# A change to a kernel

A Trainium2 kernel in Tile. Each change is traced through the code before it is run; then its result is given, and at the end why.

## The reference

~~~python
import numpy as np
import jax
import jax.numpy as jnp
def _softmax(x, axis=-1):
    return jax.nn.softmax(x, axis=axis)
def _gelu(x):
    return jax.nn.gelu(x, approximate=True)
def _silu(x):
    return jax.nn.silu(x)
def _sigmoid(x):
    return jax.nn.sigmoid(x)
def _layernorm(x, axis=-1, eps=1e-05):
    m = jnp.mean(x, axis=axis, keepdims=True)
    v = jnp.var(x, axis=axis, keepdims=True)
    return (x - m) / jnp.sqrt(v + eps)
def _scatter_add(tgt, idx, src, axis=0):
    return tgt.at[idx].add(src)
def _segment_sum(src, seg, n):
    return jax.ops.segment_sum(src, seg, n)
kernel_name = 'mk_macaron_d1_jaxref_r4_e671de'
def setup_inputs(seed: int=0):
    np.random.seed(seed)
    _w = jnp.asarray
    def _L0_attn_setup():
        import jax, jax.numpy as jnp
        import numpy as np
        EMB, HEADS = (256, 16)
        S = EMB // HEADS
        key = jax.random.key(seed)
        ks = jax.random.split(key, 7)
        b, t = (2, 512)
        sc = 0.02
        return {'x': jax.random.normal(ks[0], (b, t, EMB), jnp.float32), 'W_down': jax.random.normal(ks[1], (EMB, EMB), jnp.float32) * sc, 'tokeys': jax.random.normal(ks[2], (HEADS, S, S), jnp.float32) * sc, 'toqueries': jax.random.normal(ks[3], (HEADS, S, S), jnp.float32) * sc, 'tovalues': jax.random.normal(ks[4], (HEADS, S, S), jnp.float32) * sc, 'W_unify': jax.random.normal(ks[5], (EMB, EMB), jnp.float32) * sc, 'b_unify': jax.random.normal(ks[6], (EMB,), jnp.float32) * sc}
    _L0_attn_in = _L0_attn_setup()
    def _L0_ffn_setup():
        import jax, jax.numpy as jnp
        import numpy as np
        E = 8
        C = 320
        D = 256
        H = 1024
        B, S = (4, 512)
        key = jax.random.key(seed)
        ks = jax.random.split(key, 12)
        sc = 0.02
        return {'input': jax.random.normal(ks[0], (B, S, D), jnp.float32), 'router_w': jax.random.normal(ks[1], (D, E), jnp.float32) * sc, 'router_b': jnp.zeros((E,), jnp.float32), 'w1': jax.random.normal(ks[2], (E, D, H), jnp.float32) * sc, 'b1': jnp.zeros((E, H), jnp.float32), 'w2': jax.random.normal(ks[3], (E, H, D), jnp.float32) * sc, 'b2': jnp.zeros((E, D), jnp.float32), 'ow1': jax.random.normal(ks[4], (D, H), jnp.float32) * sc, 'ob1': jnp.zeros((H,), jnp.float32), 'ow2': jax.random.normal(ks[5], (H, D), jnp.float32) * sc, 'ob2': jnp.zeros((D,), jnp.float32)}
    _L0_ffn_in = _L0_ffn_setup()
    _d = {'L0_attn_x': _L0_attn_in['x'], 'L0_attn_W_down': _L0_attn_in['W_down'], 'L0_attn_tokeys': _L0_attn_in['tokeys'], 'L0_attn_toqueries': _L0_attn_in['toqueries'], 'L0_attn_tovalues': _L0_attn_in['tovalues'], 'L0_attn_W_unify': _L0_attn_in['W_unify'], 'L0_attn_b_unify': _L0_attn_in['b_unify'], 'L0_ffn_router_w': _L0_ffn_in['router_w'], 'L0_ffn_router_b': _L0_ffn_in['router_b'], 'L0_ffn_w1': _L0_ffn_in['w1'], 'L0_ffn_b1': _L0_ffn_in['b1'], 'L0_ffn_w2': _L0_ffn_in['w2'], 'L0_ffn_b2': _L0_ffn_in['b2'], 'L0_ffn_ow1': _L0_ffn_in['ow1'], 'L0_ffn_ob1': _L0_ffn_in['ob1'], 'L0_ffn_ow2': _L0_ffn_in['ow2'], 'L0_ffn_ob2': _L0_ffn_in['ob2']}
    _x0 = _d['L0_attn_x']
    _d['L0_attn_x'] = jax.random.normal(jax.random.fold_in(jax.random.key(seed), 1), (8, 1024, 256), dtype=_x0.dtype)
    del _x0
    return _d
def reference(L0_attn_x, L0_attn_W_down, L0_attn_tokeys, L0_attn_toqueries, L0_attn_tovalues, L0_attn_W_unify, L0_attn_b_unify, L0_ffn_router_w, L0_ffn_router_b, L0_ffn_w1, L0_ffn_b1, L0_ffn_w2, L0_ffn_b2, L0_ffn_ow1, L0_ffn_ob1, L0_ffn_ow2, L0_ffn_ob2):
    def _L0_attn_ref(x, W_down, tokeys, toqueries, tovalues, W_unify, b_unify):
        import jax, jax.numpy as jnp
        import numpy as np
        EMB, HEADS = (256, 16)
        S = EMB // HEADS
        b, t, e = x.shape
        h, s = (HEADS, S)
        scale = s ** (-0.25)
        xd = (x @ W_down).reshape(b, t, h, s)
        keys = jnp.einsum('bthk,hik->bthi', xd, tokeys) * scale
        queries = jnp.einsum('bthk,hik->bthi', xd, toqueries) * scale
        values = jnp.einsum('bthk,hik->bthi', xd, tovalues)
        dot = jnp.einsum('bqhs,bkhs->bhqk', queries, keys)
        attn = jax.nn.softmax(dot, axis=-1)
        out = jnp.einsum('bhqk,bkhs->bqhs', attn, values).reshape(b, t, e)
        return out @ W_unify + b_unify
    def _L0_ffn_ref(input, router_w, router_b, w1, b1, w2, b2, ow1, ob1, ow2, ob2):
        import jax, jax.numpy as jnp
        import numpy as np
        E = 8
        C = 320
        D = 256
        H = 1024
        B, S = (4, 512)
        Bq, Sq, Dq = input.shape
        N = Bq * Sq
        xf = input.reshape(N, Dq)
        probs = jax.nn.softmax(xf @ router_w + router_b, axis=-1)
        eid = jnp.argmax(probs, axis=-1)
        onehot = jax.nn.one_hot(eid, E, dtype=xf.dtype)
        rank = (jnp.cumsum(onehot, axis=0)[jnp.arange(N), eid] - 1.0).astype(jnp.int32)
        valid = rank < C
        pos = jnp.where(valid, rank, 0)
        vmask = valid.astype(xf.dtype)[:, None]
        buf = jnp.zeros((E, C, Dq), xf.dtype).at[eid, pos].add(xf * vmask)
        h = jax.nn.relu(jnp.einsum('ecd,edh->ech', buf, w1) + b1[:, None, :])
        y = jnp.einsum('ech,ehd->ecd', h, w2) + b2[:, None, :]
        y_tok = y[eid, pos] * vmask
        yov = jax.nn.relu(xf @ ow1 + ob1) @ ow2 + ob2
        out = y_tok + yov * (1.0 - vmask)
        return out.reshape(Bq, Sq, Dq)
    x = L0_attn_x
    x = x + 0.5 * _L0_ffn_ref(_layernorm(x, axis=-1), L0_ffn_router_w, L0_ffn_router_b, L0_ffn_w1, L0_ffn_b1, L0_ffn_w2, L0_ffn_b2, L0_ffn_ow1, L0_ffn_ob1, L0_ffn_ow2, L0_ffn_ob2)
    x = x + _L0_attn_ref(_layernorm(x, axis=-1), L0_attn_W_down, L0_attn_tokeys, L0_attn_toqueries, L0_attn_tovalues, L0_attn_W_unify, L0_attn_b_unify)
    x = x + 0.5 * _L0_ffn_ref(_layernorm(x, axis=-1), L0_ffn_router_w, L0_ffn_router_b, L0_ffn_w1, L0_ffn_b1, L0_ffn_w2, L0_ffn_b2, L0_ffn_ow1, L0_ffn_ob1, L0_ffn_ow2, L0_ffn_ob2)
    return x
_drawn_inputs = setup_inputs
def setup_inputs(seed=0):
    import zlib
    import numpy as np
    out = dict(_drawn_inputs(seed))
    spreads = {'L0_ffn_router_b': (0.0, 0.1),
     'L0_ffn_b1': (0.0, 0.285),
     'L0_ffn_b2': (0.0, 0.1),
     'L0_ffn_ob1': (0.0, 0.1),
     'L0_ffn_ob2': (0.0, 0.1)}
    factors = {'L0_attn_W_down': 8.0,
     'L0_attn_tokeys': 8.0,
     'L0_attn_toqueries': 8.0,
     'L0_attn_tovalues': 8.0,
     'L0_attn_W_unify': 8.0,
     'L0_attn_b_unify': 7.205}
    for name, (base, spread) in spreads.items():
        noise = np.random.default_rng([zlib.crc32(name.encode()), seed]).standard_normal(out[name].shape)
        drawn = base * np.exp(spread * noise) if base else spread * noise
        out[name] = jnp.asarray(drawn.astype(out[name].dtype))
    for name, factor in factors.items():
        out[name] = (out[name] * factor).astype(out[name].dtype)
    return out
~~~

## The kernel

This version passes the check below. Parts that the changes do not touch are left out, as marked.

~~~python
# ... lines 1 to 5 stand in the diff
from concourse._compat import with_exitstack
from concourse.ap import dram_disjoint_views
from concourse.masks import make_identity
F32 = mybir.dt.float32
I32 = mybir.dt.int32
F32R = mybir.dt.float32r
AF = mybir.ActivationFunctionType
ALU = mybir.AluOpType
AX = mybir.AxisListType
P = 128
B, T, D = 8, 1024, 256
N = B * T
NT = N // P
TB = T // P
KC = D // P
E, CAP, H = 8, 320, 1024
MC = H // P
SLOTS = E * CAP
REST = N - CAP
SURE = N - SLOTS
ROWS = SLOTS + REST
WIDE = 512
TAIL = 448
HEADS, S = 16, 16
# ... lines 30 to 35 stand in the diff
    ctx: ExitStack, tc, x_in, w_down, bdq, bdk, bdv, wu, b_unify,
    router_w, router_b, w1, b1t, w2, b2, ow1, ob1t, ow2, ob2, out,
):
    nc = tc.nc
    PSUM, DRAM = bass.MemoryType.PSUM, bass.MemoryType.DRAM
# ... lines 41 to 54 stand in the diff
            yield
    xs = [const.tile([P, TB, D], F32, tag=f"x{b}", name=f"x{b}") for b in range(B)]
    def load_x(b, src=x_in):
        nc.sync.dma_start(out=xs[b], in_=src[b].rearrange("(t p) d -> p t d", p=P))
    for b in range(3):
        load_x(b)
    def xt(t):
        return xs[t // TB][:, t % TB, :]
    def load(name, src, shape, pool=const):
        t = pool.tile(shape, F32, tag=name, name=name)
        nc.scalar.dma_start(out=t, in_=src)
        return t
    rw_sb = load("rw", router_w.rearrange("(k p) e -> p k e", p=P), [P, KC, E])
    rb_sb = load("rb", router_b.partition_broadcast(P), [P, E])
    b1_sb = load("b1", b1t, [P, E * MC])
    ob1_sb = load("ob1", ob1t, [P, MC])
    ob2_sb = load("ob2", ob2.partition_broadcast(P), [P, D])
    nc.gpsimd.tensor_scalar(ob2_sb, ob2_sb, 0.5, None, ALU.mult)
    ident = const.tile([P, P], F32, tag="ident", name="ident")
# ... lines 74 to 77 left out
    with tc.tile_pool(name="setup", bufs=1) as once:
        before = once.tile([P, P], F32, tag="before", name="before")
# ... lines 80 to 85 left out
    first = const.tile([P, E], F32, tag="first", name="first")
# ... lines 87 to 91 left out
    bufs = [dram.tile([ROWS, W], F32, tag=f"buf{f}", name=f"buf{f}") for f in range(2)]
    after_first = dram.tile([N, D], F32, tag="after_first", name="after_first")
    ahead_of_last = dram.tile([N, D], F32, tag="ahead", name="ahead_of_last")
    def clear(f, zero):
        for at, end in ((0, SLOTS), (SLOTS + SURE, ROWS)):
            nc.sync.dma_start(
                out=bufs[f][at:end, :].rearrange("(p r) d -> p r d", r=20),
                in_=zero[: (end - at) // 20].unsqueeze(1).to_broadcast(
                    [(end - at) // 20, 20, W]
                ),
            )
    small = ctx.enter_context(tc.tile_pool(name="small", bufs=3))
    ARRAY, DVE, POOL = 0, 1, 2
# ... lines 105 to 135 left out
    def norm_stats(name, b, mean, rstd):
        for _ in norm_steps(name, b, mean, rstd):
            pass
    def normed(pool, tag, name, t, mean, rstd, on=None, numbered=False):
        xn = pool.tile([P, W if numbered else D], F32, tag=tag, name=name)
# ... lines 141 to 147 left out
    def transposed(pool, tag, name, rows):
        width = sum(n for _, n in rows)
        ps = big(f"pt_{name}").rearrange("p (k c) -> p k c", k=KC)
        at = 0
        for r, n in rows:
            for k in range(KC):
                nc.tensor.transpose(
                    ps[:, k, at : at + n], r[:n, k * P : (k + 1) * P], ident[:n, :n]
                )
            at += n
        to = pool.tile([P, KC, width], F32, tag=tag, name=name)
        nc.scalar.copy(to, ps[:, :, :width])
        return to
    class Sized:
        def __init__(self, pool, sizes, other):
            self.pool, self.sizes, self.other = pool, sizes, other
        def tile(self, shape, dtype, tag, name):
            if tag not in self.sizes:
# ... lines 166 to 173 stand in the diff
    sums = []
    for i in range(2):
        t = const.tile([P, 4 + TB, E], F32, tag=f"sums{i}", name=f"sums{i}")
        nc.gpsimd.memset(t, 0.0)
        sums.append(t)
    def sums_before(vec, whole, width):
        a, b = (t[:, :, :width] for t in sums)
        nc.vector.tensor_copy(a[:, 5:, :], whole[:, : TB - 1, :])
        for step in (1, 2, 4):
            vec.tensor_tensor(b[:, 4:, :], a[:, 4:, :], a[:, 4 - step : -step, :], ALU.add)
            a, b = b, a
        return a[:, 4:, :]
    class Layer:
        def __init__(self, f):
            self.f = f
            def kept(name, shape, dtype=F32):
                return const.tile(shape, dtype, tag=f"{name}{f}", name=f"{name}{f}")
            self.mean = kept("mean", [P, NT])
            self.rstd = kept("rstd", [P, NT])
            self.slot = kept("slot", [P, NT], I32)
            self.count = kept("count", [P, 1], I32)
            self.seen = kept("seen", [P, E], F32R)
            self.lost = kept("lost", [P, 1], F32R)
            nc.vector.memset(self.seen.bitcast(F32), 0.0)
            nc.vector.memset(self.lost.bitcast(F32), 0.0)
            self.views = dram_disjoint_views(bufs[f], NT)
            self.old = ahead_of_last if f else x_in.rearrange("b t d -> (b t) d")
            new = out.rearrange("b t d -> (b t) d") if f else after_first
            self.new = dram_disjoint_views(new, ROWS // P + E)
        def of(self, t):
            return self.mean[:, t : t + 1], self.rstd[:, t : t + 1]
        def places(self, b, logits, pool, bank, vec):
            f, r = self.f, f"{self.f}_{b}"
            def wide(name, dtype=F32):
                return pool.tile([P, TB, E], dtype, tag="wide", name=f"{name}{r}")
            def one(name, dtype=F32):
                return pool.tile([P, TB], dtype, tag="one", name=f"{name}{r}")
# ... lines 211 to 240 left out
            count = pool.tile([P, E], F32, tag="count", name=f"counted{r}")
# ... lines 242 to 267 left out
            count = pool.tile([P, 1], F32, tag="count", name=f"lost{r}")
            nc.vector.tensor_reduce(count, past.bitcast(F32), AX.X, ALU.add)
            vec.tensor_tensor(self.lost, self.lost.bitcast(F32), count, ALU.add)
            if b == B - 1:
                yield ARRAY
                ps = bank(f"count{f}")
                nc.tensor.matmul(
                    ps[:, :E], lhsT=ones_r, rhs=self.lost.to_broadcast([P, E]),
                    start=True, stop=True,
                )
                nc.vector.tensor_copy(self.count, ps[:, :1])
            yield POOL
        def at(self, t):
            return bass.IndirectOffsetOnAxis(ap=self.slot[:, t : t + 1], axis=0)
        def send(self, t, xn):
            nc.gpsimd.indirect_dma_start(
                out=self.views[t], out_offset=self.at(t), in_=xn, in_offset=None,
                bounds_check=ROWS - 1, oob_is_err=True,
# ... lines 286 to 292 stand in the diff
                for t in range(b * TB + 4 * q, b * TB + 4 * q + 4):
# ... lines 294 to 302 stand in the diff
                        nc.tensor.matmul(
                            pl[:, at : at + E],
                            lhsT=xnt[:, k, i * P : (i + 1) * P],
                            rhs=rw_sb[:, k, :],
                            start=(k == 0),
                            stop=(k == KC - 1),
                        )
            logits = pool.tile([P, TB, E], F32, tag="logits", name=f"logits{self.f}_{b}")
            nc.vector.tensor_tensor(
                logits,
                pl[:, : TB * E].rearrange("p (t e) -> p t e", e=E),
# ... lines 314 to 425 stand in the diff
                    nc.gpsimd.iota(
                        zero[:, D : D + 1].bitcast(I32), pattern=[[1, 1]], base=N,
                        channel_multiplier=1,
                    )
                    clear(0, zero)
# ... lines 431 to 474 stand in the diff
            for i in range(2):
# ... lines 476 to 501 stand in the diff
            [(kind, int(h)) for kind, h in order.split()] for order in (
                "s0 s1 m2 m3 s0 s1 m2 m3 s0 s1", "s2 s3 m0 m1 s2 s3 m0 m1 s2 s3"
            )
        ]
        ORDER_OF_LAST = [("s", h) for _ in range(3) for h in range(4)]
        def bank(name):
            return use.sc.tile([P, 512], F32, tag="sc", name=name)
        def bank_v(name):
            return use.pm.tile([P, 512], F32, tag="pm", name=name)
        vps, V = [], S + 1
        for i in range(2):
            vp = kept.tile([P, TB * HEADS * V + S], F32, tag=f"vp{i}", name=f"vp{i}")
            nc.gpsimd.memset(vp, 1.0)
# ... lines 515 to 536 stand in the diff
        ]
        mrows = [dram.tile([P, 32], F32, tag=f"mrows{i}", name=f"mrows{i}") for i in range(4)]
        qts, kts, halves, outs_t, outs = {}, {}, {}, {}, {}
        def rows_transposed(name, b, mean, rstd, used):
            def rows(q):
                return [
                    normed(
                        use.pool, "xn", f"{name}_{b}_{t}", b * TB + t, mean[:, t : t + 1],
                        rstd[:, t : t + 1], nc.gpsimd,
# ... lines 546 to 552 left out
                to = use.pool.tile([P, KC, 512], F32, tag="xnt", name=f"T{name}_{b}_{q}")
# ... lines 554 to 564 left out
        def prepare(b):
# ... lines 566 to 573 left out
            def project(q, xnt):
                cols = slice(q * 512, (q + 1) * 512)
                xd = use.pool.tile([P, KC, 512], F32, tag="xd", name=f"xd{b}_{q}")
# ... lines 577 to 595 left out
                for m in range(KC):
# ... lines 597 to 602 left out
                    whole = use.pool.tile([P, 512], F32, tag="whole", name=f"whole_{b}_{q}_{m}")
# ... lines 604 to 607 left out
                for t in range(4 * q, 4 * q + 4, 2):
                    ps = bank(f"pv_{b}_{t}")
                    for i in range(2):
                        at = (t % 4 + i) * P
                        for m in range(KC):
                            nc.tensor.matmul(
                                ps[:, i * D + m * P : i * D + (m + 1) * P],
                                lhsT=xd[:, m, at : at + P],
                                rhs=bdv_sb[:, m, :],
                                start=True,
                                stop=True,
                            )
                    nc.scalar.copy(
                        vps[b % 2][:, : TB * HEADS * V].rearrange(
                            "p (t h s) -> p t h s", h=HEADS, s=V
                        )[:, t : t + 2, :, :S],
                        ps.rearrange("p (t h s) -> p t h s", h=HEADS, s=S),
# ... lines 625 to 630 stand in the diff
                    yield POOL
# ... lines 632 to 639 stand in the diff
                )
            nc.sync.dma_start(out=qt.bitcast(F32), in_=qrows[b][rows].rearrange("r c t -> (r c) t"))
        def lowest(n, q):
            ts = slice(4 * q, 4 * q + 4)
            low = use.pool.tile([P, 4, 4], F32, tag="lowest", name=f"lowest_{n}_{q}")
            both = use.pool.tile([P, 4, 4, 2], F32, tag="lowboth", name=f"lowboth_{n}_{q}")
            high = both.bitcast(F32R)[:, :, :, 0]
            for to in (low, high):
                nc.vector.tensor_tensor(
                    to, halves[n][:, ts, 0, :], halves[n][:, ts, 1, :], ALU.min
                )
            nc.vector.tensor_tensor(both[:, :, :, 1], low, both[:, :, :, 0], ALU.subtract)
            def spread():
                turned = use.pool.tile([P, 32], F32, tag="lowturned", name=f"lowturned_{n}_{q}")
                nc.vector.transpose(out=turned, in_=both.rearrange("p t h i -> p (t h i)"))
                at = (2 * n + q) % 4
                nc.sync.dma_start(out=mrows[at], in_=turned)
                nc.sync.dma_start(
                    out=ms[at].bitcast(F32)[0 : P : S, :].rearrange("c (b j) -> c b j", j=32),
                    in_=mrows[at].rearrange("(b c) j -> c b j", b=16),
                )
            later.append(spread)
        def passes(n, m, u, order, todo):
# ... lines 663 to 693 left out
                    ex = use.pool.tile([P, 512], F32, tag="ex", name=f"ex_{n}_{u}_{h}")
# ... lines 695 to 709 left out
                avs[n, q] = use.av.tile([P, 512], F32, tag="av", name=f"av_{n}_{q}")
# ... lines 711 to 724 left out
            turned = use.pool.tile([P, 512], F32, tag="turned", name=f"turned_{n}_{q}")
            nc.vector.transpose(out=turned, in_=avs[n, q])
            by = turned.rearrange("p (j r) -> p j r", r=32)
            rec = use.pool.tile([P, 16], F32, tag="rec", name=f"rec_{n}_{q}")
# ... lines 729 to 742 left out
                o = outs[b, g // 2, q] = use.pool.tile([P, 512], F32, tag="ho", name=f"ho_{n}_{q}")
# ... lines 744 to 771 left out
            logits = use.pool.tile([P, TB, E], F32, tag="logits", name=f"logits1_{b}")
# ... lines 773 to 800 left out
        def stats(b):
            sl = slice(b * TB, (b + 1) * TB)
            yield from norm_steps(f"a{b}", b, amean[:, sl], arstd[:, sl])
        later = []
        def afterwards(n=0):
            for _ in range(len(later) - n):
                later.pop(0)()
        beside = []
        def due(kind):
            return min((w for w in beside if w[1] == kind), key=lambda w: w[0], default=None)
        def step(kind):
            work = due(kind)
            if work is None:
                return
            try:
                work[1] = next(work[2]) or ARRAY
            except StopIteration:
                beside.remove(work)
        def done_by(n):
            while any(by <= n for by, _, _ in beside):
                for kind in (POOL, DVE, ARRAY):
                    if any(by <= n and what == kind for by, what, _ in beside):
                        step(kind)
        def queue(n):
            b, g = divmod(n, G)
            if n + 2 < PAIRS:
                fetch(n + 2)
            if g == 0:
                if b > 0:
                    beside.append([n, ARRAY, unify(b - 1)])
                if b + 1 < B:
# ... lines 832 to 855 stand in the diff
                    weigh(*last, parts=parts)
            for n in range(PAIRS):
                ahead = n + 1 < PAIRS
                queue(n)
                for u in range(UNITS):
                    todo = {}
                    old = len(later)
                    slots = SLOTS_OF[n % G < 2]
                    if ahead:
                        passes(n, n + 1, u, ORDERS[0], todo)
                        other = u % TB in slots[0] and due(ARRAY) is not None
                        whole = other or u % TB < 2
# ... lines 868 to 873 left out
                    else:
                        passes(n, None, u, ORDER_OF_LAST, todo)
                        weighed()
                        other = False
# ... lines 878 to 883 left out
                    if not other:
                        step(POOL)
                    last = (n, u, [todo["ex", h] for h in range(4)])
                    afterwards(len(later) - old)
                    if ahead and u % TB == TB - 1:
                        lowest(n + 1, u // TB)
                if ahead:
                    done_by(n)
            weighed()
            afterwards()
# ... lines 894 to 947 stand in the diff
def kernel(**inputs):
    import numpy as _np
    import concourse.bacc as _bacc
    import concourse.tile as _tile
    from concourse import mybir as _mybir
    from concourse.bass_utils import run_bass_kernel_spmd as _run
    a = {k.split("_", 2)[2]: _np.ascontiguousarray(v) for k, v in inputs.items()}
    def blocks(w, groups, apart):
        to = _np.zeros((P, groups, P), w.dtype)
        per = HEADS // groups
        for h in range(HEADS):
            r, c = (h % 8) * S, (h % per) * apart
            to[r : r + S, h // per, c : c + S] = w[h].T
        return to
# ... lines 962 to 986 left out
    for name, v in arrays.items():
        feed[f"in_{name}_dram"] = v
        args.append(
            nc.dram_tensor(
# ... lines 991 to 993 left out
    for i, (shape, dtype) in enumerate(_OUTS):
        dt = _mybir.dt.from_np(_np.dtype(dtype))
        args.append(nc.dram_tensor(f"out_{i}_dram", shape, dt, kind="ExternalOutput").ap())
# ... lines 997 to 1001 left out
~~~

## The check

Each version is built for the chip and then run in the instruction-level simulator with its race detector on. The run must end, and the outputs must be finite and agree with the reference within bounds. A version can fail by a data race, a semaphore race, a deadlock, NaN or inf, wrong values, a read of memory that it has not written, or a refusal by the build. The simulator fills memory that was never written with NaN and refuses most reads of bytes that still belong to an earlier tile. Tile gives a tile its slot at its first write; tiles of one tag take their slots in the order in which the code first writes them, while other ready work may be reordered; a deadlock over slots is found when the kernel is built.

## Change 1, to the kernel above

~~~diff
--- before.py
+++ after.py
@@ -1,5 +1,5 @@
 from contextlib import ExitStack, contextmanager
-from itertools import islice
+from itertools import chain, islice
 import concourse.bass as bass
 import concourse.tile as tile
 from concourse import mybir
@@ -30,6 +30,7 @@
 G = HEADS // 4
 EPS = 1e-5
 W = D + 4
+BESIDE = 8
 AHEAD = 5
 @with_exitstack
 def macaron(
@@ -41,14 +42,15 @@
     const = ctx.enter_context(tc.tile_pool(name="const", bufs=1))
     dram = ctx.enter_context(tc.tile_pool(name="dram", bufs=1, space=DRAM))
     psum = {}
+    ordered = {mybir.EngineType.PE, mybir.EngineType.Activation, mybir.EngineType.DVE}
     def big(name):
         return psum["big"].tile([P, 1024], F32, tag="big", name=name)
     def acc(name):
         return psum["acc"].tile([P, 512], F32, tag="acc", name=name)
     @contextmanager
-    def two_sizes(name):
+    def two_sizes(name, bigs):
         with tc.tile_pool(
-            name=f"{name}_big", bufs=3, space=PSUM, reuse_waits="tile"
+            name=f"{name}_big", bufs=bigs, space=PSUM, reuse_waits="tile"
         ) as psum["big"], tc.tile_pool(
             name=f"{name}_acc", bufs=2, space=PSUM, reuse_waits="tile"
         ) as psum["acc"]:
@@ -166,8 +168,8 @@
                 return self.other.tile(shape, dtype, tag=tag, name=name)
             return self.pool.tile(shape, dtype, tag=tag, name=name, bufs=self.sizes[tag])
     @contextmanager
-    def space(name, sizes, other=None):
-        with tc.tile_pool(name=name, bufs=1, reuse_waits="tile") as pool:
+    def space(name, sizes, other=None, side=None):
+        with tc.tile_pool(name=name, bufs=1, side=side, reuse_waits="tile") as pool:
             yield Sized(pool, sizes, other)
     amean = const.tile([P, NT], F32, tag="amean", name="amean")
     arstd = const.tile([P, NT], F32, tag="arstd", name="arstd")
@@ -286,7 +288,7 @@
             )
         def route(self, pool, b):
             sl = slice(b * TB, (b + 1) * TB)
-            norm_stats(f"f{self.f}_{b}", b, self.mean[:, sl], self.rstd[:, sl])
+            yield from norm_steps(f"f{self.f}_{b}", b, self.mean[:, sl], self.rstd[:, sl])
             pl = acc(f"pl_{self.f}_{b}")
             rows = []
             for q in range(TB // 4):
@@ -294,9 +296,11 @@
                     rows.append(
                         normed(pool, "send", f"rn_{self.f}_{t}", t, *self.of(t), numbered=True)
                     )
+                yield
                 xnt = transposed(
                     pool, "xnt", f"rT_{self.f}_{b}_{q}", [(r, P) for r in rows[4 * q :]]
                 )
+                yield
                 for i in range(4):
                     at = (4 * q + i) * E
                     for k in range(KC):
@@ -314,112 +318,114 @@
                 rb_sb.unsqueeze(1).to_broadcast([P, TB, E]),
                 ALU.add,
             )
-            for _ in self.places(b, logits, pool, acc, nc.vector):
-                pass
+            yield from self.places(b, logits, pool, acc, nc.vector)
             for i, xn in enumerate(rows):
                 self.send(b * TB + i, xn)
-        def hidden(self, pool, tag, name, wa, xnt, width, bias):
-            hs = []
-            for m in range(0, MC, 2):
-                ps = big(f"ph_{name}_{m}")
-                for i in range(2):
-                    for k in range(KC):
-                        nc.tensor.matmul(
-                            ps[:, i * 512 : i * 512 + width],
-                            lhsT=wa[:, k, (m + i) * P : (m + i + 1) * P],
-                            rhs=xnt[:, k, :],
-                            start=(k == 0),
-                            stop=(k == KC - 1),
-                        )
-                h = pool.tile([P, 2, width], F32, tag=tag, name=f"h_{name}_{m}")
-                nc.scalar.activation(
-                    h[:, 0, :], ps[:, :width], AF.Relu, bias=bias[:, m : m + 1]
-                )
-                nc.vector.tensor_scalar(
-                    h[:, 1, :], ps[:, 512 : 512 + width], bias[:, m + 1 : m + 2], 0.0,
-                    ALU.add, ALU.max,
-                )
-                hs += [h[:, 0, :], h[:, 1, :]]
-            return hs
-        def load(self, pool, name, at, count):
-            rows = []
-            for c in range(0, count, P):
+        def load(self, pool, name, at, count, weights, bias, after):
+            rows, olds = [], []
+            ids = pool.tile([P, WIDE // P], I32, tag="ids", name=f"ids_{name}")
+            for i, c in enumerate(range(0, count, P)):
                 n = min(P, count - c)
-                r = pool.tile([P, W], F32, tag="rows", name=f"rows_{name}_{c}")
+                r = pool.tile([P, W], F32, tag="rows", name=f"rows_{name}_{i}")
                 nc.sync.dma_start(out=r[:n, :], in_=bufs[self.f][at + c : at + c + n, :])
                 rows.append((r, n))
-            return rows
-        def block(self, pool, name, rows, weights, bias, after):
-            wa, wb = weights
-            count = sum(n for _, n in rows)
-            xnt = transposed(pool, "xet", f"bT_{name}", rows)
-            def tokens(r, n):
-                return dict(
-                    at=bass.IndirectOffsetOnAxis(ap=r[:n, D : D + 1].bitcast(I32), axis=0),
+            for i, (r, n) in enumerate(rows):
+                nc.gpsimd.tensor_copy(ids[:n, i : i + 1], r[:n, D : D + 1].bitcast(I32))
+                old = pool.tile([P, D], F32, tag="old", name=f"old_{name}_{i}")
+                nc.gpsimd.indirect_dma_start(
+                    out=old[:n, :], out_offset=None, in_=self.old,
+                    in_offset=bass.IndirectOffsetOnAxis(ap=ids[:n, i : i + 1], axis=0),
                     bounds_check=N - 1, oob_is_err=False,
                 )
-            olds = []
-            for i, (r, n) in enumerate(rows):
-                old = pool.tile([P, D], F32, tag="old", name=f"old_{name}_{i}")
-                by = tokens(r, n)
-                nc.gpsimd.indirect_dma_start(
-                    out=old[:n, :], out_offset=None, in_=self.old, in_offset=by.pop("at"), **by
-                )
                 olds.append(old)
-            hs = self.hidden(pool, "he", name, wa, xnt, count, bias)
-            for (r, n), old in zip(rows, olds):
-                nc.vector.tensor_tensor(old[:n, :], old[:n, :], after[:n, :], ALU.add)
-            for i, ((r, n), old) in enumerate(zip(rows, olds)):
-                c = i * P
-                ps = acc(f"pe_{name}_{c}")
-                for m in range(MC):
-                    nc.tensor.matmul(
-                        ps[:n, :D], lhsT=hs[m][:, c : c + n], rhs=wb[:, m, :],
-                        start=(m == 0), stop=(m == MC - 1),
-                    )
-                y = pool.tile([P, D], F32, tag="y", name=f"y_{name}_{c}")
-                nc.vector.scalar_tensor_tensor(
-                    y[:n, :], ps[:n, :D], 0.5, old[:n, :], ALU.mult, ALU.add
-                )
-                by = tokens(r, n)
-                nc.gpsimd.indirect_dma_start(
-                    out=self.new.pop(0), out_offset=by.pop("at"), in_=y[:n, :], in_offset=None,
-                    **by,
-                )
+            return name, rows, ids, olds, weights, bias, after
+        def blocks(self, pool, those):
+            those = iter(those)
+            one, xnt = next(those, None), None
+            while one is not None:
+                name, rows, ids, olds, (wa, wb), bias, after = one
+                width = sum(n for _, n in rows)
+                if xnt is None:
+                    xnt = transposed(pool, "xet", f"bT_{name}", rows)
+                    yield
+                following = next(those, None)
+                for (_, n), old in zip(rows, olds):
+                    nc.vector.tensor_tensor(old[:n, :], old[:n, :], after[:n, :], ALU.add)
+                hs = []
+                for m in range(0, MC, 2):
+                    ps = big(f"ph_{name}_{m}")
+                    for i in range(2):
+                        for k in range(KC):
+                            nc.tensor.matmul(
+                                ps[:, i * 512 : i * 512 + width],
+                                lhsT=wa[:, k, (m + i) * P : (m + i + 1) * P],
+                                rhs=xnt[:, k, :],
+                                start=(k == 0),
+                                stop=(k == KC - 1),
+                            )
+                    h = pool.tile([P, 2, width], F32, tag="he", name=f"h_{name}_{m}")
+                    nc.scalar.activation(
+                        h[:, 0, :], ps[:, :width], AF.Relu, bias=bias[:, m : m + 1]
+                    )
+                    nc.vector.tensor_scalar(
+                        h[:, 1, :], ps[:, 512 : 512 + width], bias[:, m + 1 : m + 2], 0.0,
+                        ALU.add, ALU.max,
+                    )
+                    hs += [h[:, 0, :], h[:, 1, :]]
+                    yield
+                if following is not None:
+                    xnt = transposed(pool, "xet", f"bT_{following[0]}", following[1])
+                for i, ((_, n), old) in enumerate(zip(rows, olds)):
+                    ps = acc(f"pe_{name}_{i}")
+                    for m in range(MC):
+                        nc.tensor.matmul(
+                            ps[:n, :D], lhsT=hs[m][:, i * P : i * P + n], rhs=wb[:, m, :],
+                            start=(m == 0), stop=(m == MC - 1),
+                        )
+                    y = pool.tile([P, D], F32, tag="y", name=f"y_{name}_{i}")
+                    nc.vector.scalar_tensor_tensor(
+                        y[:n, :], ps[:n, :D], 0.5, old[:n, :], ALU.mult, ALU.add
+                    )
+                    nc.gpsimd.indirect_dma_start(
+                        out=self.new.pop(0),
+                        out_offset=bass.IndirectOffsetOnAxis(ap=ids[:n, i : i + 1], axis=0),
+                        in_=y[:n, :], in_offset=None, bounds_check=N - 1, oob_is_err=False,
+                    )
+                    yield
+                one = following
         def expert(self, pool, e):
             name = f"{self.f}_{e}"
             wa = pool.tile([P, KC, H], F32, tag="wa", name=f"wa_{name}")
             wb = pool.tile([P, MC, D], F32, tag="wb", name=f"wb_{name}")
-            nc.sync.dma_start(out=wa, in_=w1[e].rearrange("(k p) f -> p k f", p=P))
-            nc.sync.dma_start(out=wb, in_=w2[e].rearrange("(m p) d -> p m d", p=P))
             bb = pool.tile([P, D], F32, tag="bb", name=f"bb_{name}")
             nc.sync.dma_start(out=bb, in_=b2[e].partition_broadcast(P))
             nc.gpsimd.tensor_scalar(bb, bb, 0.5, None, ALU.mult)
-            rows = self.load(pool, f"e{name}", e * CAP, CAP)
-            self.block(pool, f"e{name}", rows, (wa, wb), b1_sb[:, e * MC : (e + 1) * MC], bb)
-        def load_past(self, pool, at, width):
-            return at, self.load(pool, f"o{self.f}_{at}", SLOTS + at, width)
-        def past(self, pool, weights, loaded):
-            at, rows = loaded
-            self.block(pool, f"o{self.f}_{at}", rows, weights, ob1_sb, ob2_sb)
+            one = self.load(
+                pool, f"e{name}", e * CAP, CAP, (wa, wb), b1_sb[:, e * MC : (e + 1) * MC], bb
+            )
+            nc.sync.dma_start(out=wa, in_=w1[e].rearrange("(k p) f -> p k f", p=P))
+            nc.sync.dma_start(out=wb, in_=w2[e].rearrange("(m p) d -> p m d", p=P))
+            return one
         def feed_forward(self, start, following=None):
             f = self.f
             def sure(b):
                 return max(0, ((b + 1) * T - SLOTS) // WIDE)
-            with two_sizes(f"ps{f}"), space(
-                f"ffn{f}", {"oa": 1, "ob": 1, "he": 6, "rows": 12, "old": 8, "xet": 2, "y": 4,
-                            "zero": 1}
-            ) as main:
+            def run(steps):
+                for _ in steps:
+                    pass
+            with space(f"ffn{f}", {
+                "oa": 1, "ob": 1, "he": 4, "rows": 6, "old": 6, "ids": 4, "xet": 2, "y": 2, "zero": 1
+            }) as main:
                 oa = main.tile([P, KC, H], F32, tag="oa", name=f"oa{f}")
                 ob = main.tile([P, MC, D], F32, tag="ob", name=f"ob{f}")
-                def weights():
-                    nc.sync.dma_start(out=oa, in_=ow1.rearrange("(k p) f -> p k f", p=P))
-                    nc.sync.dma_start(out=ob, in_=ow2.rearrange("(m p) d -> p m d", p=P))
-                def past(loaded):
-                    for one in loaded:
-                        self.past(main, (oa, ob), one)
-                def load(start, stop):
-                    return [self.load_past(main, i * WIDE, WIDE) for i in range(start, stop)]
+                def past(at, width=WIDE):
+                    return self.load(
+                        main, f"o{f}_{at}", SLOTS + at, width, (oa, ob), ob1_sb, ob2_sb
+                    )
+                def rest():
+                    count = nc.values_load(self.count[0:1, 0:1], min_val=0, max_val=N)
+                    with tc.If(count > SURE):
+                        run(self.blocks(main, (past(at, TAIL) for at in range(SURE, REST, TAIL))))
                 if f == 0:
                     zero = main.tile([P, W], F32, tag="zero", name="zero")
                     nc.gpsimd.memset(zero, 0.0)
@@ -431,44 +437,42 @@
                     nc.sync.dma_start(out=after_first[:1, :], in_=zero[:1, :D])
                     for b in range(3, B):
                         load_x(b)
-                weights()
-                with space(f"route{f}", {
-                    "send": 16, "xnt": 2, "wide": 6, "one": 8, "logits": 2, "count": 2
-                }, main) as pool:
-                    loaded = load(0, 2) if start else []
-                    at = len(loaded)
-                    for b in range(start, B):
-                        last = b == B - 1
-                        if last and start:
-                            for _ in range(2):
-                                more = load(at, at + 2)
-                                at += 2
-                                past(loaded)
-                                loaded = more
-                            self.route(pool, b)
-                            past(loaded)
-                            loaded = load(at, sure(b - 1))
-                            past(loaded)
-                            at = sure(b - 1)
+                nc.sync.dma_start(out=oa, in_=ow1.rearrange("(k p) f -> p k f", p=P))
+                nc.sync.dma_start(out=ob, in_=ow2.rearrange("(m p) d -> p m d", p=P))
+                sizes = {"send": 16, "xnt": 2, "wide": 6, "one": 8, "logits": 2, "count": 2}
+                with two_sizes(f"ps{f}", 3):
+                    with space(f"route{f}", sizes, main) as pool:
+                        if f == 0:
+                            at, those = 0, []
+                            for b in range(B):
+                                run(self.route(pool, b))
+                                run(self.blocks(main, iter(those)))
+                                end = min(sure(b), BESIDE) if b < B - 1 else at
+                                those = [past(i * WIDE) for i in range(at, end)]
+                                at = end
                         else:
-                            self.route(pool, b)
-                            past(loaded)
-                            loaded = load(at, sure(b)) if not last else []
-                            at = max(at, sure(b)) if not last else at
-                with space(f"experts{f}", {"wa": 2, "wb": 2, "bb": 2}, main) as pool:
-                    for e in range(E):
-                        self.expert(pool, e)
+                            at = sure(B - 2)
+                            with tc.manual_schedule(engines=ordered):
+                                routing = self.route(pool, B - 1)
+                                for _ in self.blocks(main, (past(i * WIDE) for i in range(at))):
+                                    next(routing, None)
+                                run(routing)
+                    with space(f"experts{f}", {"wa": 2, "wb": 2, "bb": 2}, main) as pool:
+                        with tc.manual_schedule(engines=ordered):
+                            end = at if f == 0 else sure(B - 1)
+                            run(self.blocks(main, chain(
+                                (self.expert(pool, e) for e in range(E)),
+                                (past(i * WIDE) for i in range(at, end)),
+                            )))
+                    if f:
+                        rest()
                 if f == 0:
-                    following(
-                        main, lambda: past(load(at, at + 1)), lambda: past(load(at + 1, at + 2))
-                    )
-                    clear(1, zero)
-                else:
-                    past(load(at, at + 2))
-                count = nc.values_load(self.count[0:1, 0:1], min_val=0, max_val=N)
-                with tc.If(count > SURE):
-                    for more in range(SURE, REST, TAIL):
-                        past([self.load_past(main, more, TAIL)])
+                    with two_sizes(f"ps{f}_last", 2):
+                        following(self.blocks(
+                            main, (past(i * WIDE) for i in range(at, sure(B - 1)))
+                        ), main)
+                        clear(1, zero)
+                        rest()
     def attention_weights(once):
         wu_sb = once.tile([P, G // 2, D], F32, tag="wu", name="wu")
         for r in range(0, P, 2 * S):
@@ -476,26 +480,43 @@
                 nc.scalar.dma_start(
                     out=wu_sb[r + i * S : r + (i + 1) * S, :, :], in_=wu[r : r + S, i::2, :]
                 )
-        both = []
-        for name, bd in (("bdq", bdq), ("bdk", bdk)):
-            t = once.tile([P, KC, P], F32, tag=name, name=name)
-            for g in range(G):
-                nc.scalar.dma_start(
-                    out=t[:, g // 2, (g % 2) * 64 : (g % 2) * 64 + 64].rearrange(
-                        "p (h r) -> p h r", r=S
-                    ),
-                    in_=bd[:, g, :].rearrange("p (h r) -> p h r", r=2 * S)[:, :, :S],
-                )
-            both.append(t)
         return (
             load("wd", w_down.rearrange("(k p) m -> p k m", p=P), [P, KC, D], once),
-            *both,
             load("bdv", bdv, [P, KC, P], once),
             wu_sb,
             load("bu", b_unify.partition_broadcast(P), [P, D], once),
         )
+    def both_weights(bd_sb):
+        turn = []
+        with tc.tile_pool(name="both", bufs=1) as once, tc.tile_pool(
+            name="ps_both", bufs=3, space=PSUM
+        ) as banks:
+            def bank(name):
+                return banks.tile([P, 512], F32, tag="both", name=name)
+            for name, bd in (("q", bdq), ("k", bdk)):
+                w = once.tile([P, KC, P], F32, tag=f"w{name}", name=f"w{name}")
+                for g in range(G):
+                    nc.scalar.dma_start(
+                        out=w[:, g // 2, (g % 2) * 64 : (g % 2) * 64 + 64].rearrange(
+                            "p (h r) -> p h r", r=S
+                        ),
+                        in_=bd[:, g, :].rearrange("p (h r) -> p h r", r=2 * S)[:, :, :S],
+                    )
+                ps = bank(f"turn{name}")
+                for m in range(KC):
+                    nc.tensor.transpose(ps[:, m * P : (m + 1) * P], w[:, m, :], ident)
+                t = once.tile([P, KC, P], F32, tag=f"turn{name}", name=f"turn{name}")
+                nc.vector.tensor_copy(t, ps[:, : KC * P].rearrange("p (m c) -> p m c", m=KC))
+                turn.append(t)
+            ps = bank("both")
+            for m in range(KC):
+                nc.tensor.matmul(
+                    ps[:, m * P : (m + 1) * P], lhsT=turn[0][:, m, :], rhs=turn[1][:, m, :],
+                    start=True, stop=True,
+                )
+            nc.vector.tensor_copy(bd_sb, ps[:, : KC * P].rearrange("p (m c) -> p m c", m=KC))
     def attention(use, kept, weights, router):
-        wd_sb, bdq_sb, bdk_sb, bdv_sb, wu_sb, bu_sb = weights
+        wd_sb, bdv_sb, wu_sb, bu_sb = weights
         PAIRS, UNITS = B * G, 2 * TB
         SLOTS_OF = [((0, 1, 4), (2, 3, 5, 6)), ((0, 1, 3, 5), (2, 4, 6))]
         ORDERS = [
@@ -515,22 +536,7 @@
             vps.append(vp)
         ms = []
         bd_sb = kept.tile([P, KC, P], F32, tag="bd", name="bd")
-        def both_weights():
-            turn = []
-            for name, w in (("q", bdq_sb), ("k", bdk_sb)):
-                ps = bank(f"turn{name}")
-                for m in range(KC):
-                    nc.tensor.transpose(ps[:, m * P : (m + 1) * P], w[:, m, :], ident)
-                t = use.pool.tile([P, KC, P], F32, tag="xn", name=f"turn{name}")
-                nc.scalar.copy(t, ps[:, : KC * P].rearrange("p (m c) -> p m c", m=KC))
-                turn.append(t)
-            ps = bank("both")
-            for m in range(KC):
-                nc.tensor.matmul(
-                    ps[:, m * P : (m + 1) * P], lhsT=turn[0][:, m, :], rhs=turn[1][:, m, :],
-                    start=True, stop=True,
-                )
-            nc.scalar.copy(bd_sb, ps[:, : KC * P].rearrange("p (m c) -> p m c", m=KC))
+        both_weights(bd_sb)
         qrows = [dram.tile([D, 2, T], F32, tag=f"qrows{b}", name=f"qrows{b}") for b in range(B)]
         krows = [
             dram.tile([2, D, 2, T], F32, tag=f"krows{b}", name=f"krows{b}") for b in range(B)
@@ -625,6 +631,8 @@
                     )
                 yield
             yield from rows_transposed("an", b, mean, rstd, project)
+            beside.append([G * b + 2, POOL, biased(b)])
+        def biased(b):
             for t in range(TB):
                 nc.gpsimd.tensor_tensor(xs[b][:, t, :], xs[b][:, t, :], bu_sb, ALU.add)
                 if t % 2:
@@ -632,8 +640,8 @@
         def fetch(n):
             b, g = divmod(n, G)
             rows = slice(g * 64, (g + 1) * 64)
-            qt = qts[n] = use.pool.tile([P, T], F32R, tag="q", name=f"q_{n}")
-            kt = kts[n] = use.pool.tile([P, 2, T], F32R, tag="k", name=f"k_{n}")
+            qt = qts[n] = use.pool.tile([P, T], F32R, tag=f"q{n % 3}", name=f"q_{n}")
+            kt = kts[n] = use.pool.tile([P, 2, T], F32R, tag=f"k{n % 3}", name=f"k_{n}")
             for i in range(2):
                 nc.sync.dma_start(
                     out=kt[:, i, :].bitcast(F32), in_=krows[b][i, rows].rearrange("r c t -> (r c) t")
@@ -832,24 +840,38 @@
                     beside.append([n + 1, POOL, prepare(b + 1)])
             if g == 1 and b > 0:
                 beside.append([n + 4, DVE, route(b - 1)])
-        def run():
+        def first_pair(others):
             for i in range(4):
                 m = use.pool.tile([P, 512], F32R, tag=f"m{i}", name=f"m{i}")
                 nc.gpsimd.memset(m.bitcast(F32), 0.0)
                 ms.append(m)
-            for b in range(AHEAD, B):
+            def steps():
+                yield from stats(0)
+                yield POOL
+                yield from prepare(0)
+                fetch(0)
+                for u in range(UNITS):
+                    yield ARRAY
+                    todo = {}
+                    for order in ORDERS:
+                        passes(None, 0, u, order, todo)
+                    if u % TB == TB - 1:
+                        lowest(0, u // TB)
+                    elif u % TB == 0:
+                        afterwards()
+                yield DVE
+                afterwards()
+            beside.append([0, DVE, steps()])
+            for b in range(1, AHEAD - 1):
+                beside.append([b + 1, DVE, stats(b)])
+            for _ in others:
+                for kind in (DVE, DVE, POOL, ARRAY, DVE, POOL, ARRAY):
+                    step(kind)
+            done_by(B)
+        def run():
+            for b in range(AHEAD - 1, B):
                 beside.append([G * (b - 1) - 1, DVE, stats(b)])
-            fetch(0)
             fetch(1)
-            for u in range(UNITS):
-                todo = {}
-                for order in ORDERS:
-                    passes(None, 0, u, order, todo)
-                step(POOL)
-                if u == TB - 1:
-                    lowest(0, 0)
-            lowest(0, 1)
-            afterwards()
             last = None
             def weighed(parts=(0, 1)):
                 if last is not None:
@@ -894,54 +916,49 @@
             done_by(PAIRS + G)
             for _ in unify(B - 1, TB // 2):
                 pass
-        def begin():
-            both_weights()
-            for _ in prepare(0):
-                pass
-        return begin, run
+        return first_pair, run
     layers = [Layer(0), Layer(1)]
     class Use:
         pool = sc = pm = av = None
     class Banks:
-        @staticmethod
-        def tile(shape, dtype, tag, name):
-            return acc(name)
+        def __init__(self, pool):
+            self.pool = pool
+        def tile(self, shape, dtype, tag, name):
+            return self.pool.tile(shape, dtype, tag="bank", name=name)
     use = Use()
-    begin, run = attention(use, const, attention_weights(const), layers[1])
+    first_pair, run = attention(use, const, attention_weights(const), layers[1])
     def reload(b):
         load_x(b, after_first.rearrange("(b t) d -> b t d", t=T))
-    def first_pair(main, nine, ten):
+    def beside_last(blocks, main):
+        for b in range(AHEAD - 1):
+            reload(b)
         sizes = {"xn": 4, "xnt": 1, "xd": 1, "kh": 1, "kl": 1, "qh": 1, "ql": 1, "whole": 1}
-        with space("first", sizes, main) as use.pool:
-            use.sc = Banks
-            for b in range(AHEAD):
-                if b == 0:
-                    for i in range(AHEAD - 1):
-                        reload(i)
-                if b == 1:
-                    begin()
-                    nine()
-                if b == AHEAD - 1:
-                    ten()
-                    reload(b)
-                sl = slice(b * TB, (b + 1) * TB)
-                norm_stats(f"a{b}", b, amean[:, sl], arstd[:, sl])
-    layers[0].feed_forward(0, first_pair)
-    for b in range(AHEAD, B):
-        reload(b)
+        with space("first", sizes, early) as use.pool, tc.tile_pool(
+            name="ps_first", bufs=2, space=PSUM, reuse_waits="tile"
+        ) as banks:
+            use.sc = use.pm = Banks(banks)
+            with tc.manual_schedule(engines=ordered):
+                first_pair(blocks)
     sizes = {
-        "ex": 8, "ho": 4, "xn": 4, "xnt": 1, "q": 3, "k": 3, "ot0": 1, "ot1": 1, "turned": 1,
-        "xd": 1, "whole": 1, "kh": 2, "kl": 2, "qh": 2, "ql": 2, "m0": 1, "m1": 1, "m2": 1,
-        "m3": 1, "lowest": 2, "lowboth": 2, "lowturned": 2, "halves": 2, "rec": 2, "logits": 1,
-        "wide": 3, "one": 6, "count": 2, "send": 2,
+        "q0": 1, "k0": 1, "m0": 1, "m1": 1, "m2": 1, "m3": 1, "lowest": 2, "lowboth": 2,
+        "lowturned": 2, "halves": 2,
     }
-    with space("attn", sizes) as use.pool, tc.tile_pool(
-        name="ps_sc", bufs=4, space=PSUM, reuse_waits="tile"
-    ) as use.sc, tc.tile_pool(
-        name="ps_pm", bufs=3, space=PSUM, reuse_waits="tile"
-    ) as use.pm, tc.tile_pool(name="ps_av", bufs=1, space=PSUM, reuse_waits="tile") as use.av:
-        ordered = {mybir.EngineType.PE, mybir.EngineType.Activation, mybir.EngineType.DVE}
-        with tc.manual_schedule(engines=ordered):
+    with space("early", sizes, side="right") as early:
+        layers[0].feed_forward(0, beside_last)
+        for b in range(AHEAD - 1, B):
+            reload(b)
+        sizes = {
+            "ex": 8, "ho": 4, "xn": 4, "xnt": 1, "q1": 1, "q2": 1, "k1": 1, "k2": 1, "ot0": 1,
+            "ot1": 1, "turned": 1, "xd": 1, "whole": 1, "kh": 2, "kl": 2, "qh": 2, "ql": 2,
+            "rec": 2, "logits": 1, "wide": 3, "one": 6, "count": 2, "send": 2,
+        }
+        with space("attn", sizes, early) as use.pool, tc.tile_pool(
+            name="ps_sc", bufs=4, space=PSUM, reuse_waits="tile"
+        ) as use.sc, tc.tile_pool(
+            name="ps_pm", bufs=3, space=PSUM, reuse_waits="tile"
+        ) as use.pm, tc.tile_pool(
+            name="ps_av", bufs=1, space=PSUM, reuse_waits="tile"
+        ) as use.av, tc.manual_schedule(engines=ordered):
             run()
     layers[1].feed_forward(B - 1)
 _OUTS = [((B, T, D), "float32")]
~~~

### Trace

1. Hunks in order.
- Imports, `BESIDE = 8`, `ordered` moved up, `two_sizes(name, bigs)`, `space(..., side=None)`.
- `route` becomes a generator with yields. Tags: send, xnt, big, acc.
- `hidden`/`block` become `load` (rows, new `ids`, `old` gathers) and the pipelined generator `blocks`. Tags: he 6 to 4, rows 12 to 6, old 8 to 6, y 4 to 2, acc, big.
- `expert` returns a loaded block. `feed_forward` is reordered, with three `manual_schedule` regions of its own or of its callee.
- `both_weights` moves into its own pools, "both" and three PSUM banks. The `bdq`/`bdk` constants go.
- `biased(b)` is split from `prepare`. q and k get tags by `n % 3`.
- `first_pair` becomes a scheduler run beside the last blocks. `run` starts at `fetch(1)`.
- `early` is a right-side pool. `Banks` holds two PSUM banks.

2. Which overflow rows may be read when? `sure(b)` is `max(0, ((b+1)*1024 - 2560)//512)`: 0, 0, 1, 3, 5, 7, 9, 11 for b = 0..7. For f = 0 the loads after routing b end at 0, 0, 1, 3, 5, 7, 8 and, for b = 7, at `at` = 8. Each load follows its `route(b)`. The list loaded at b = 6 is block 7, run at b = 7, and the last list is empty, so no block is dropped. Experts follow with `range(8, 8)` empty, then blocks 8, 9, 10, then `rest()`. For f = 1, `at = sure(6)` = 9, so blocks 0..8 run beside the last routing, then experts, 9, 10, `rest()`. Every block is covered once.

3. Are there enough output views? `ROWS` = 2560 + 7872 = 10432, and 10432//128 + 8 = 89. Pops: 8·3 = 24 for experts, 11·4 = 44 for the sure blocks, and `rest()` has 2240/448 = 5 blocks of 4, giving 20. The total of 88 fits.

4. Does `reload(b)` for b = 0..3 read `after_first` before blocks 8..10 and `rest()` write it? It does stand earlier. An overflow row's index never exceeds its token's index, since the rows are numbered in token order. Rows from 8·512 = 4096 on hold tokens of 4096 or more, which are batches 4 and up. `AHEAD - 1` = 4 batches need tokens below 4096 only, and experts are already written. Batches 4..7 reload after `feed_forward` returns. Values are right.

5. Slots in `blocks`, full width. `following = next(those, None)` loads 4 rows and 4 olds while the current block holds 4 olds. Rows: the current four were last read by the transpose and the ids copy, both earlier. Olds: 6 slots, so following olds 2 and 3 wait for current olds 0 and 1, freed by the `scalar_tensor_tensor` into y 0 and y 1. Those need acc, hs and a y slot (two exist), none of which needs a following old. Even with Pool in code order (gather 2, gather 3, scatter 0) there is no cycle. Experts hold 3 + 3 = 6.

6. Are 4 `he` slots enough? A block writes four and all are read by its last row's matmuls. The next block's first write comes after those matmuls in code. The following `transposed` uses `xet` (2 slots: current and following) and not `he`. It holds.

7. For f = 0 two blocks are loaded as a list: 8 rows and 8 olds against 6. Row 6 waits for the transpose of row 0, emitted after `route(b+1)`. Could that transpose wait on the sends of b+1, which must wait for row 6's read of `bufs[0]`? The transpose needs only row 0 and a `big` slot behind `route(b+1)`'s transposes. Those need send tiles, 16 of them, whose slots come from the sends of b-1. Those precede the load. Olds 6 and 7 wait for block 1's results, behind `places` in acc order, and `places` does not need the sends. This part is outside `manual_schedule`, so other ready work passes. No cycle.

8. Manual region in f = 1. `pl` holds one acc bank from the first router matmul until the logits read, across yields. `pe_...` tiles use the other one at a time: each is written and read before the next yield. With `places`, one held bank is safe. Its middle lines are left out, and the count matmul printed is copied with no yield between. The routing ends within the 73 steps or in `run(routing)`. The sends come after it, and `experts` loads after both.

9. `ids`: `nc.gpsimd.tensor_copy(ids[:n, i:i+1], ...)` copies int32 to int32 in SBUF. Values stay below 2^24, so an fp32 path is exact. It is written before both indirect DMAs that read it. It lives until the scatters; two blocks live against 4 slots. Unfilled expert slots carry ids of N or more, so those gathers skip. Are all six old slots filled before? Sure blocks with real tokens run before experts in both layers, so stale finite bytes stand there, and the scatters skip those rows.

10. PSUM: 3·2 + 2 = 8 banks; the last phase is 2·2 + 2 plus `ps_first` 2 = 8. "ps_both" closes before. Attention keeps 4 + 3 + 1. In `first_pair` score and maximum banks share 2: one order interleaves m2 and m3, two open banks. The reducing lines are left out. `prepare(0)` already ran on two `acc` banks.

11. `both_weights`: the four DMAs fill `w` at (g//2, (g%2)·64), 64 columns each, for both names. Transpose, DVE copy, matmul, DVE copy into `bd_sb`. DVE may read PSUM. The algebra is as before.

12. `first_pair` order. `steps()` does stats(0), prepare(0), `fetch(0)`, 16 units, lowest at u = 7 and 15, with `afterwards()` at u = 8 and the end. `ms` has four tiles, memset first. Deadlines 0, 2, 3, 4 and `biased(0)` at 2 are all met by `done_by(8)`. In `run`, stats(4) is due by 11, before batch 4 is prepared from n = 12. `biased(b)` is due at 4b+2, after the normed reads that precede its append and before `unify(b)` is queued at 4b+4. For b = 7 this is 30, reached by `done_by(30)`.

13. Do tiles outlive the "first" pool? q0, k0, m0..m3, halves, lowest, lowboth and lowturned are in `early`, which stays open over attention. xn, kh and the like end in DRAM rows. `fetch(3)` reuses q0 after pair 0, as three rotating slots would.

14. SBUF, at the experts of layer 0, bytes per partition. xs 65536. Other printed constants about 30100 (vp 17536, wd 2048, wu 2048, bu, bdv, bd, ob2 1024 each, the rest small). Main: 8192 + 8192 + 16384 + 6336 + 6144 + 128 + 8192 + 2048 + 1056 = 56672. Experts 2·(8192 + 8192 + 1024) = 34816. Early: 4096 + 8192 + 8192 + about 1150 = 21630. The sum is about 208750. The Trainium skill's SBUF page gives about 208 KiB usable, so about 4100 remain for `small` and the constants left out. Tight, but the printed lines fit. The "first" pool, about 22 KiB, is smaller than the experts.

15. Weighing. No fault follows from the printed lines. The riskiest access is the early `reload(b)` ahead of the remaining scatters, closed by row index ≤ token index with `BESIDE = 8`. What remains open is the SBUF margin and the hidden bank use in `passes` with two banks. The forecast is a pass.

Verdict before the run: it passes the check (chance of passing: 75 in 100).

### Result

The version passed the check.

## Why change 1 passed

A near version gave wrong values:

~~~text
output 0 (8, 1024, 256): relative error 9.934e-02 (under 2e-2 is asked for); farthest at (0, 574, 147): -5.475337028503418 for -1.7729703187942505
~~~

From that version to this one:

~~~diff
--- before.py
+++ after.py
@@ -632,4 +632,5 @@
                 yield
             yield from rows_transposed("an", b, mean, rstd, project)
+            beside.append([G * b + 2, POOL, biased(b)])
         def biased(b):
             for t in range(TB):
@@ -838,5 +839,4 @@
                 if b + 1 < B:
                     beside.append([n + 1, POOL, prepare(b + 1)])
-                    beside.append([n + 3, POOL, biased(b + 1)])
             if g == 1 and b > 0:
                 beside.append([n + 4, DVE, route(b - 1)])
@@ -863,5 +863,4 @@
                 afterwards()
             beside.append([0, DVE, steps()])
-            beside.append([1, POOL, biased(0)])
             for b in range(1, AHEAD - 1):
                 beside.append([b + 1, DVE, stats(b)])
~~~

The weakest place is the in-place bias add, `nc.gpsimd.tensor_tensor(xs[b][:, t, :], xs[b][:, t, :], bu_sb, ALU.add)`. It must follow every read of batch `b` by its statistics and by `normed` inside `prepare(b)`. The rule comes from the code: `due(kind)` takes the earliest deadline only among generators whose next kind matches, so a deadline does not order two generators. Tile then keeps whatever order the code emitted, so a wrong order gives wrong values and no race.

The passing line is `beside.append([G * b + 2, POOL, biased(b)])`, placed after `yield from rows_transposed(...)`. The adder does not exist before all reads are emitted. `done_by(n)` finishes it before `unify(b)` is queued.

The near version queued `beside.append([1, POOL, biased(0)])` at the start. `steps()` waits as ARRAY at each bare `yield` inside `prepare(0)`, and probably as DVE during `stats(0)`, whose yields in `norm_steps` are left out, so `step(POOL)` picks `biased(0)`. The bias then enters the layernorm input. The message, finite with relative error 9.934e-02 and its farthest point in batch 0, fits that. The removed `biased(b + 1)` with `n + 3` had the same opening whenever `prepare(b + 1)` stood as ARRAY; its share of the error is not separated by the message.

The trace in hindsight. The forecast was right. Step 12 decided it: `biased(b)` comes "after the normed reads that precede its append". Step 15 nevertheless named the early `reload(b)` as the riskiest access, and nothing in the trace asked what happens if the adder is queued earlier. Recounted: 24 + 44 + 20 = 88 of 89 views, 73 yields, 56672 bytes for main, and 8 banks in both phases. Steps 8, 10 and 14 rested on left-out lines (the middle of `places`, the bank use in `passes`, and `small` with the unprinted constants). The pass settles the two-bank and SBUF doubts for build and simulator; a chip was not run.

To carry over. When in-place updates become generators picked by kind and deadline, check that the update is queued only after the last read of the old value is emitted, since a later deadline does not hold it back while the reader waits under another kind.
